# A change to a kernel

A Trainium2 kernel in Tile for eight cores. Each change is traced through the code before it is run; then its result is given, and at the end why.

## The inputs

From the reference program:

~~~python
kernel_name = 'mk_early_fusion_d1_tok_img1024_r4_0d92e9'
~~~

The reference program's inputs, by name, type and shape, before any split over the cores:

~~~text
x: bfloat16 [32, 3, 96, 96]
txt: bfloat16 [32, 77, 256]
L0_tok_ln1_g: bfloat16 [768]
L0_tok_ln1_b: bfloat16 [768]
L0_tok_W_proj: bfloat16 [768, 256]
L0_tok_b_proj: bfloat16 [256]
L0_tok_ln2_g: bfloat16 [256]
L0_tok_ln2_b: bfloat16 [256]
L0_tok_cls_token: bfloat16 [1, 1, 256]
L0_tok_pos_emb: bfloat16 [1, 37, 256]
L0_attn_Wq: bfloat16 [256, 256]
L0_attn_Wk: bfloat16 [256, 256]
L0_attn_Wv: bfloat16 [256, 256]
L0_attn_Wf1: bfloat16 [256, 32]
L0_attn_Wf2: bfloat16 [32, 256]
L0_attn_Wbeta: bfloat16 [256, 8]
L0_attn_Wog1: bfloat16 [256, 32]
L0_attn_Wog2: bfloat16 [32, 256]
L0_attn_norm_w: bfloat16 [256]
L0_attn_Wo: bfloat16 [256, 256]
L0_ffn_phi_w: bfloat16 [2048, 256]
L0_ffn_phi_b: bfloat16 [2048]
L0_ffn_expert_w: bfloat16 [64, 256, 256]
L0_ffn_expert_b: bfloat16 [64, 256]
~~~

## The kernel

This version passes the check below.

~~~python
import numpy as np
import ml_dtypes
import concourse.bass as bass
from concourse import mybir
from concourse.kernels.custom_comms.mesh import (
    tile_mesh_allgather_device,
    tile_mesh_alltoall_device,
)
BF = mybir.dt.bfloat16
F32 = mybir.dt.float32
U16 = mybir.dt.uint16
A = mybir.AluOpType
AF = mybir.ActivationFunctionType
GROUPS = [list(range(8))]
NT = 114
DBG = None
def input_shard_spec():
    ax = ("core_a", "core_b", "hbm")
    return {
        "x": (ax, None, None, None),
        "txt": (ax, None, None),
        "L0_ffn_expert_w": (ax, None, None),
        "L0_ffn_expert_b": (ax, None),
    }
def host_consts():
    p = np.arange(128)
    ident = np.eye(128)
    blk = (p[:, None] // 32 == p[None, :] // 32).astype(np.float64)
    blkm = blk / 32.0
    indp = (p[:, None] % 32 == p[None, :] % 32).astype(np.float64)
    indn = (p[:, None] // 32 == np.arange(4)[None, :]).astype(np.float64)
    id32 = (p[:, None] % 32 == np.arange(32)[None, :]).astype(np.float64)
    ones = np.ones((128, 128))
    perm = np.zeros((128, 128))
    for row in range(NT):
        tok = row + 1 if row < 36 else (0 if row == 36 else row)
        perm[row, tok] = 1.0
    cb = np.concatenate([ident, blk, blkm, indp, indn, id32, ones, perm], axis=1)
    s = (p % 16)[:, None]
    t = (np.arange(32) % 16)[None, :]
    lt = s < t
    same = [(s >> k) == (t >> k) for k in range(5)]
    ma = lt & same[1]
    mb = lt & same[2] & ~same[1]
    mc = lt & same[3] & ~same[2]
    md = lt & ~same[3]
    mq = (s <= np.arange(16)[None, :])
    cm = np.concatenate([ma, mb, mc, md, mq], axis=1).astype(np.uint16) * 0xFFFF
    cu = np.zeros((NT, 143))
    for tok in range(NT):
        c, t_ = divmod(tok, 16)
        if t_ <= 7:
            cu[tok, c * 17:c * 17 + 17] -= 1.0
            if c >= 1:
                cu[tok, 136 + c - 1] -= 1.0
        elif c < 7:
            cu[tok, 136 + c] -= 1.0
        cu[tok, c * 17 + 1 + t_:c * 17 + 17] += 1.0
    return cb.astype(ml_dtypes.bfloat16), cm.astype(np.uint16), cu.astype(np.float32)
def kernel(tc, ins, outs):
    nc = tc.nc
    pin = [True]
    class Ordered:
        def __init__(self, eng):
            self.eng = eng
        def __getattr__(self, name):
            f = getattr(self.eng, name)
            def call(*a, **k):
                ins = f(*a, **k)
                if pin[0]:
                    tc.keep_in_program_order(ins)
                return ins
            return call
    V, S, P, T = Ordered(nc.vector), Ordered(nc.scalar), Ordered(nc.gpsimd), Ordered(nc.tensor)
    out = outs[0][:, :, :]
    ins = {k: v[(slice(None),) * len(v.shape)] for k, v in ins.items()}
    cb_np, cm_np, cu_np = host_consts()
    cb_d = nc.inline_tensor(cb_np, name="cst_bf")
    cm_d = nc.inline_tensor(cm_np, name="cst_mask")
    cu_d = nc.inline_tensor(cu_np, name="cst_cum")
    def mm(o, l, r, start=True, stop=True):
        return T.matmul(o, l, r, start=start, stop=stop)
    tab = [None]
    def chain(ins):
        if tab[0] is not None:
            tc.add_manual_dep(ins.ins, tab[0].ins.name,
                              mybir.DependencyInfo(mybir.DependencyClass.NoSync, mybir.DependencyReason.DATA),
                              reason="table order")
        tab[0] = ins
        return ins
    def act(o, i, f, **k):
        ins = S.activation(o, i, f, **k)
        return ins if f in (AF.Copy, AF.Square) else chain(ins)
    def table(name):
        chain(S.preload_act_table_set(name))
    def tt(eng, o, a, b, op):
        return eng.tensor_tensor(o, a, b, op)
    TAGS = {"xsq": "bd11", "zt": "lm01", "zc": "rt", "zn": "uw00", "xnp": "re", "xr": "bd10", "gw": "bd00", "wpj": "bd01", "phn": "rtb1", "tcx": "lm10", "hp": "lm00", "pos": "tn001", "ad2": "tn011", "g2": "tn101", "adp": "tn111", "lnk0": "ltq00", "lnk1": "ltq10", "rk0": "tn002", "rk1": "tn012",
            "vc0": "uw10", "vc1": "uw11", "fm": "fm", "gm": "fm", "wk": "tn002", "wq": "tn012", "wv": "tn102", "wo": "tn112",
            "sp": "lm11", "csb": "x00", "txn": "uw01"}
    for h_ in "01":
        for n_, t_ in (("sqk", "sq"), ("pr", "sq"), ("bt", "bt"), ("t2", "bt")):
            TAGS[n_ + h_] = t_ + h_
        for n_ in ("lw0", "kn", "kb", "rt", "re"):
            TAGS[n_ + h_] = n_
        for b_ in "01":
            u_ = h_ + b_
            for n_, t_ in (("lny", "x"), ("bst", "x"), ("x", "x"), ("bs", "z"), ("sa", "uw"), ("z", "lm"), ("mt", "t2_"), ("y", "tn"), ("ysq", "u2"), ("ry", "ltq"), ("un", "u2")):
                for l_ in ("", "1", "2"):
                    TAGS[n_ + u_ + l_] = t_ + u_ + ("1" if t_ == "tn" else "")
    PERSIST = {"cb", "h0", "h1", "phT", "phbf", "eps5"}
    with tc.sbuf_pool(name="w", bufs=1) as wp, tc.psum_pool(name="ps", bufs=7) as pp, tc.psum_pool(name="pw", bufs=1) as pw:
      cur_pool = [None]
      def sb(shape, dt, name):
          pool = wp if name in PERSIST else cur_pool[0]
          return pool.tile(shape, dt, name=name, tag=TAGS.get(name, name))
      ap_cm = tc.sbuf_pool(name="a", bufs=1)
      cur_pool[0] = ap_cm.__enter__()
      if True:
        def bank(dt=F32, n=512):
            return pp.tile([128, n], dt, name="bank", tag="bank")
        table("natural_log_exp_and_others")
        warm_ps = pw.tile([128, 512], F32, name="warm")
        wz = wp.tile([128, 512], BF, name="wz")
        V.memset(wz[:], 0.0)
        def warm(n):
            for _ in range(n):
                mm(warm_ps[:], wz[:, 0:128], wz[:])
        xin = ins["x"]
        xr = sb([112, 2304], BF, "xr")
        wpj = sb([48, 16, 256], BF, "wpj")
        g1 = sb([48, 16], BF, "g1")
        b1 = sb([48, 16], BF, "b1")
        wsrc = ins["L0_tok_W_proj"].rearrange("(p q c) e -> c p q e", p=16, c=3)
        gsrc = ins["L0_tok_ln1_g"].rearrange("(p q c) -> c p q", p=16, c=3)
        bsrc = ins["L0_tok_ln1_b"].rearrange("(p q c) -> c p q", p=16, c=3)
        def ldx(eng, b, c):
            dst = xr[c * 16:c * 16 + 16, b * 576:b * 576 + 576].rearrange("p (h w) -> p h w", h=6)
            eng.dma_start(out=dst, in_=xin[b, c].rearrange("(h p) w -> p h w", p=16))
        gw = sb([112, 8, 260], BF, "gw")
        V.memset(xr[32:64, :], 0.0)
        with nc.allow_non_contiguous_dma("small strided gains"):
            for c in range(3):
                P.dma_start(out=g1[c * 16:c * 16 + 16], in_=gsrc[c])
            for c in range(3):
                nc.sync.dma_start(out=wpj[c * 16:c * 16 + 16], in_=wsrc[c])
            for k in range(9):
                ldx(nc.sync, k // 3, k % 3)
            for c in range(3):
                P.dma_start(out=b1[c * 16:c * 16 + 16], in_=bsrc[c])
            for k in range(9, 12):
                ldx(P, k // 3, k % 3)
        cb = sb([128, cb_np.shape[1]], BF, "cb")
        cm = sb([128, cm_np.shape[1]], U16, "cm")
        cu = sb([NT, 143], F32, "cu")
        nc.sync.dma_start(out=cb[:], in_=cb_d[:, :])
        ident = cb[:, 0:128]
        blk = cb[:, 128:256]
        blkm = cb[:, 256:384]
        indp = cb[:, 384:512]
        indn = cb[:, 512:516]
        id32 = cb[:, 516:548]
        ones = cb[:, 548:676]
        h0 = sb([128, 4, 256], BF, "h0")
        tcx = sb([78, 4, 256], BF, "tcx")
        nc.sync.dma_start(out=tcx[1:78], in_=ins["txt"].rearrange("b t d -> t b d"))
        def ldw(eng, name, key):
            t = sb([128, 2, ins[key].shape[1]], BF, name)
            eng.dma_start(out=t[:], in_=ins[key].rearrange("(k p) e -> p k e", p=128))
            return t
        pos = sb([72, 256], BF, "pos")
        pos0 = sb([1, 256], BF, "pos0")
        cls = sb([1, 256], BF, "cls")
        ad2 = sb([72, 256], BF, "ad2")
        g2 = sb([72, 256], BF, "g2")
        bpj = sb([1, 256], BF, "bpj")
        nc.sync.dma_start(out=bpj[:], in_=ins["L0_tok_b_proj"].unsqueeze(0))
        nc.sync.dma_start(out=pos0[:], in_=ins["L0_tok_pos_emb"][0, 0:1])
        nc.sync.dma_start(out=cls[:], in_=ins["L0_tok_cls_token"][0])
        P.dma_start(out=g2[:], in_=ins["L0_tok_ln2_g"].unsqueeze(0).to_broadcast([72, 256]))
        P.dma_start(out=pos[0:36], in_=ins["L0_tok_pos_emb"][0, 1:37])
        P.dma_start(out=pos[36:72], in_=ins["L0_tok_pos_emb"][0, 1:37])
        P.dma_start(out=ad2[:], in_=ins["L0_tok_ln2_b"].unsqueeze(0).to_broadcast([72, 256]))
        phn = sb([128, 16, 256], BF, "phn")
        nc.sync.dma_start(out=phn[:], in_=ins["L0_ffn_phi_w"].rearrange("(s p) d -> p s d", p=128))
        wf1 = ldw(nc.sync, "wf1", "L0_attn_Wf1")
        wf2 = sb([32, 256], BF, "wf2")
        wo2 = sb([32, 256], BF, "wo2")
        nc.sync.dma_start(out=wf2[:], in_=ins["L0_attn_Wf2"][:, :])
        wk = ldw(nc.sync, "wk", "L0_attn_Wk")
        wbt = ldw(nc.sync, "wbt", "L0_attn_Wbeta")
        nc.sync.dma_start(out=cu[:], in_=cu_d[:, :])
        wq = ldw(nc.sync, "wq", "L0_attn_Wq")
        nc.sync.dma_start(out=cm[:], in_=cm_d[:, :])
        wv = ldw(nc.sync, "wv", "L0_attn_Wv")
        wo1 = ldw(nc.sync, "wo1", "L0_attn_Wog1")
        nc.sync.dma_start(out=wo2[:], in_=ins["L0_attn_Wog2"][:, :])
        wo = ldw(nc.sync, "wo", "L0_attn_Wo")
        nw = sb([128, 2], BF, "nw")
        phb = sb([128, 16], BF, "phb")
        with nc.allow_non_contiguous_dma("small"):
            nc.sync.dma_start(out=nw[:], in_=ins["L0_attn_norm_w"].rearrange("(k p) -> p k", p=128))
            nc.sync.dma_start(out=phb[:], in_=ins["L0_ffn_phi_b"].rearrange("(s p) -> p s", p=128))
        on48 = sb([112, 1], F32, "on48")
        V.memset(on48[:], 1.0)
        eps5 = sb([128, 1], F32, "eps5")
        V.memset(eps5[:], 1e-5)
        epsk = sb([128, 1], F32, "epsk")
        V.memset(epsk[:], 1e-6)
        epsy = sb([128, 1], F32, "epsy")
        V.memset(epsy[:], 4e-6)
        sel = sb([2, 2, 72], BF, "sel")
        xT = sb([128, 2, 512], BF, "xT")
        RTB = [sb([128, 32, 128], BF, f"rtb{hh}") for hh in range(2)]
        V.memset(gw[32:64], 0.0)
        V.memset(gw[:, :, 256:260], 1.0)
        V.memset(xT[:], 0.0)
        g1f = sb([48, 16], F32, "g1f")
        gb = sb([48, 16, 2], BF, "gb")
        V.tensor_copy(g1f[:], g1[:])
        V.tensor_copy(gb[:, :, 1], g1[:])
        def rstd_of(var_ap, n, parts, name):
            l_ = sb([128, n], F32, name + "l")
            r = sb([128, n], F32, name)
            act(l_[0:parts, :], var_ap, AF.Ln, bias=eps5[0:parts])
            act(r[0:parts, :], l_[0:parts, :], AF.Exp, scale=-0.5)
            return r
        def normalise(src, dst, n, groups, name):
            stt_ = sb([128, groups, 6], F32, name + "st")
            mv = sb([128, groups, 2], F32, name + "mv")
            for b in range(groups):
                V.bn_stats(stt_[0:n, b, :], src[0:n, b, :])
            for b in range(groups):
                V.bn_aggr(mv[0:n, b, :], stt_[0:n, b, :])
            rs = rstd_of(mv[0:n, :, 1], groups, n, name + "rs")
            yield
            for b in range(groups):
                V.tensor_scalar(dst[0:n, b, :], src[0:n, b, :], mv[0:n, b, 0:1], rs[0:n, b:b + 1], A.subtract, A.mult)
        warm(9)
        order = [0, 8, 1, 9, 2, 10, 3, 11, 4, 12, 5, 13, 6, 14, 7, 15]
        for n_, q in enumerate(order):
            o = gw[(q // 8) * 64:(q // 8) * 64 + 48, q % 8, 0:256]
            if n_ % 3 < 2:
                V.tensor_scalar(o, wpj[:, q, :], g1f[:, q:q + 1], None, A.mult)
            else:
                act(o, wpj[:, q, :], AF.Copy, scale=g1f[:, q:q + 1])
            if n_ == 7:
                V.tensor_copy(gb[:, :, 0], b1[:])
        row_ps = bank()
        for q in range(16):
            mm(row_ps[0:2, 0:256], gb[:, q, :], wpj[:, q, :], start=(q == 0), stop=False)
        xsq = sb([112, 144, 8], BF, "xsq")
        xs1 = sb([112, 144], F32, "xs1")
        xq3 = xr[:].rearrange("p (t q) -> p t q", q=16)
        for b in range(4):
            bsl = slice(b * 576, b * 576 + 568)
            V.tensor_copy(xr[64:112, bsl], xr[0:48, b * 576 + 8:b * 576 + 576])
        zps = [bank(), bank()]
        for gp in range(2):
            for q in range(8):
                mm(zps[gp][0:72, 0:257], xr[:, gp * 1152 + q:gp * 1152 + 1152:16], gw[:, q, 0:257], start=(q == 0), stop=(q == 7))
        for gp in range(2):
            tsl = slice(gp * 72, gp * 72 + 72)
            tt(V, xsq[:, tsl], xq3[:, tsl, 0:8], xq3[:, tsl, 0:8], A.mult)
            V.tensor_reduce(xs1[:, tsl], xsq[:, tsl], mybir.AxisListType.X, A.add)
            if gp == 0:
                V.tensor_copy(sel[0:2, 0, :], cb[0:2, 0:1].to_broadcast([2, 72]))
                V.tensor_copy(sel[0:2, 1, :], cb[0:2, 1:2].to_broadcast([2, 72]))
        mm(row_ps[0:2, 0:256], cb[0:1, 0:2], bpj[:], start=False, stop=True)
        row = sb([2, 256], BF, "row")
        S.copy(row[:], row_ps[0:2, 0:256])
        csw = bank()
        for k in range(2):
            mm(csw[0:72, k * 256:k * 256 + 256], sel[:, k, :], row[:])
        csb = sb([72, 512], F32, "csb")
        S.copy(csb[:], csw[0:72, :])
        bw, cs = csb[:, 0:256], csb[:, 256:512]
        for gp in range(2):
            mm(zps[gp][0:72, 257:258], xs1[:, gp * 72:gp * 72 + 72], on48[:])
        tt(V, tcx[0:1], cls[:].unsqueeze(1).to_broadcast([1, 4, 256]), pos0[:].unsqueeze(1).to_broadcast([1, 4, 256]), A.add)
        txn = sb([78, 4, 256], BF, "txn")
        lnt = normalise(tcx, txn, 78, 4, "lnt")
        next(lnt)
        phT = sb([128, 2, 2048], BF, "phT")
        def phi_piece(k):
            kk, s8 = k // 2, k % 2
            tp = bank(BF, 1024)
            for s in range(8):
                T.transpose(tp[:, s * 128:s * 128 + 128], phn[:, s8 * 8 + s, kk * 128:kk * 128 + 128], ident)
            S.copy(phT[:, kk, s8 * 1024:s8 * 1024 + 1024], tp[:])
        P.memset(RTB[0][:], 0.0)
        vc = [sb([128, 32, 32], BF, f"vc{hh}") for hh in range(2)]
        for hh in range(2):
            P.memset(vc[hh][:], 0.0)
        hp = sb([72, 2, 256], BF, "hp")
        adp = sb([72, 256], BF, "adp")
        tt(P, adp[:], pos[:], ad2[:], A.add)
        wbe = sb([128, 2, 8, 32], BF, "wbe")
        for kk in range(2):
            P.tensor_copy(wbe[:, kk], wbt[:, kk, :].unsqueeze(2).to_broadcast([128, 8, 32]))
        nwf = sb([128, 2], F32, "nwf")
        P.tensor_copy(nwf[:], nw[:])
        phbf = sb([128, 16], F32, "phbf")
        P.tensor_copy(phbf[:], phb[:])
        wos = sb([128, 2, 256], BF, "wos")
        for hh in range(2):
            P.tensor_scalar(wos[:, hh, :], wo[:, hh, :], nwf[:, hh:hh + 1], None, A.mult)
        BD = {}
        for hh in range(2):
            for bp in range(2):
                bd_ = sb([128, 3, 16, 128], BF, f"bd{hh}{bp}")
                BD[(hh, bp)] = [bd_[:, k] for k in range(3)]
                if hh == 0:
                    for k in range(3):
                        P.memset(bd_[:, k], 0.0)
        zt = sb([72, 2, 256], F32, "zt")
        zc = sb([72, 2, 256], F32, "zc")
        zn = sb([72, 2, 256], BF, "zn")
        xnp = sb([72, 2, 256], BF, "xnp")
        mu1 = sb([72, 2, 2], F32, "mu1")
        nmu = sb([72, 2], F32, "nmu")
        var1 = sb([72, 2], F32, "var1")
        for gp in range(2):
            V.tensor_scalar(mu1[:, gp, :], zps[gp][0:72, 256:258], 1.0 / 768.0, None, A.mult)
        tt(V, var1[:], mu1[:, :, 0], mu1[:, :, 0], A.mult)
        tt(V, var1[:], mu1[:, :, 1], var1[:], A.subtract)
        rs1 = rstd_of(var1[:], 2, 72, "rs1")
        V.tensor_scalar(nmu[:], mu1[:, :, 0], -1.0, None, A.mult)
        for gp in range(2):
            V.scalar_tensor_tensor(zc[:, gp, :], cs, nmu[:, gp:gp + 1], zps[gp][0:72, 0:256], A.mult, A.add)
        list(lnt)
        for gp in range(2):
            V.scalar_tensor_tensor(zt[:, gp, :], zc[:, gp, :], rs1[0:72, gp:gp + 1], bw, A.mult, A.add)
        for kk in range(2):
            tp = bank(BF, 1024)
            for b in range(4):
                T.transpose(tp[:, b * 128:b * 128 + 78], txn[0:78, b, kk * 128:kk * 128 + 128], ident[0:78, 0:78])
            src = tp[:, 0:512].rearrange("p (b t) -> p b t", t=128)
            dst = xT[:, kk, :].rearrange("p (b t) -> p b t", t=128)
            (S.copy if kk else V.tensor_copy)(dst[:, :, 37:NT], src[:, :, 1:78])
            V.tensor_copy(dst[:, :, 0:1], src[:, :, 0:1])
        phi_piece(0)
        list(normalise(zt, zn, 72, 2, "ln0"))
        phi_piece(1)
        phi_piece(2)
        phi_piece(3)
        tt(V, zn[:], zn[:], g2[:].unsqueeze(1).to_broadcast([72, 2, 256]), A.mult)
        tt(V, hp[:], zn[:], adp[:].unsqueeze(1).to_broadcast([72, 2, 256]), A.add)
        list(normalise(hp, xnp, 72, 2, "lnp"))
        warm(4)
        for kk in range(2):
            tp = bank(BF, 1024)
            for gp in range(2):
                T.transpose(tp[:, gp * 72:gp * 72 + 72], xnp[0:72, gp, kk * 128:kk * 128 + 128], ident[0:72, 0:72])
            src = tp[:, 0:144].rearrange("p (b t) -> p b t", t=36)
            dst = xT[:, kk, :].rearrange("p (b t) -> p b t", t=128)[:, :, 1:37]
            S.copy(dst, src)
        pin[0] = False
        for b in range(4):
            nc.sync.dma_start(out=h0[0:36, b, :], in_=hp[(b % 2) * 36:(b % 2) * 36 + 36, b // 2, :])
        nc.sync.dma_start(out=h0[36:NT], in_=tcx[:])
        table("softplus")
        def lowrank_mid(w1, name):
            a = bank()
            for kk in range(2):
                mm(a[0:32, :], w1[:, kk, :], xT[:, kk, :], start=(kk == 0), stop=(kk == 1))
            m = sb([32, 512], BF, name)
            V.tensor_copy(m[:], a[0:32, :])
            return m
        def clear(bp, k):
            tc.keep_in_program_order(nc.vector.memset(BD[(1, bp)][k], 0.0))
        def proj(w, hh):
            r = bank()
            for kk in range(2):
                mm(r[:], w[:, kk, hh * 128:hh * 128 + 128], xT[:, kk, :], start=(kk == 0), stop=(kk == 1))
            return r
        fm = lowrank_mid(wf1, "fm")
        for k in range(3):
            clear(0, k)
        kps = [proj(wk, hh) for hh in range(2)]
        sp = sb([NT, 4, 256], F32, "sp")
        for bp in range(2):
            fz = bank()
            for i in range(2):
                b = bp * 2 + i
                mm(fz[0:NT, i * 256:i * 256 + 256], fm[:, b * 128:b * 128 + NT], wf2[:])
            act(sp[:, bp * 2:bp * 2 + 2, :].rearrange("p b e -> p (b e)"), fz[0:NT, :], AF.Softplus, scale=-1.0)
        table("silu_and_others")
        KS, Q2, BT, G2 = [None] * 2, [None] * 2, [None] * 2, [None] * 2
        SS = [None, None]
        bps, qps = [], []
        for hh in range(2):
            b_ = bank()
            for kk in range(2):
                mm(b_[:], wbe[:, kk, hh * 4:hh * 4 + 4, :], xT[:, kk, :], start=(kk == 0), stop=(kk == 1))
            bps.append(b_)
            ks = sb([128, 512], BF, f"ks{hh}")
            act(ks[:], kps[hh][:], AF.Silu)
            KS[hh] = ks
            sq = sb([128, 512], BF, f"sqk{hh}")
            tc.keep_in_program_order(tt(V, sq[:], ks[:], ks[:], A.mult))
            if hh == 0:
                clear(1, 0)
            else:
                clear(1, 1)
                clear(1, 2)
            bt = sb([128, 512], BF, f"bt{hh}")
            act(bt[:], bps[hh][:], AF.Tanh, scale=0.5)
            BT[hh] = bt
            qp = proj(wq, hh)
            q2 = sb([128, 32, 16], BF, f"q2{hh}")
            act(q2[:].rearrange("p c t -> p (c t)"), qp[:], AF.Silu)
            Q2[hh] = q2
            ss = bank()
            mm(ss[:], blk, sq[:])
            SS[hh] = ss
        table("natural_log_exp_and_others")
        def late_proj():
            table("silu_and_others")
            for hh in range(2):
                vp = proj(wv, hh)
                act(vc[hh][:, :, 16:32], vp[:].rearrange("p (c t) -> p c t", t=16), AF.Silu)
            gm = lowrank_mid(wo1, "gm")
            for hh in range(2):
                gz = bank()
                mm(gz[:], wo2[:, hh * 128:hh * 128 + 128], gm[:])
                g = sb([128, 512], BF, f"gt{hh}")
                act(g[:], gz[:], AF.Tanh, scale=0.5)
                G2[hh] = g
            table("natural_log_exp_and_others")
        BL, RT, VB, RQ, DI = {}, {}, {}, {}, {}
        def spread(dst, src, gsl, engs):
            for j in range(4):
                q = slice(32 * j, 32 * j + 32)
                o, i_ = gsl(dst[q, :, 32 * j:32 * j + 32]), gsl(src[q])
                e = engs[j]
                if e is S:
                    S.copy(o, i_)
                else:
                    e.tensor_copy(o, i_)
        def front(hh):
            el = sb([128, 32, 17], BF, f"el{hh}")
            er = sb([128, 32, 17], BF, f"er{hh}")
            dc = sb([128, 4, 7], BF, f"dc{hh}")
            ces = []
            for bp in range(2):
                ce = bank()
                for i in range(2):
                    mm(ce[:, i * 143:i * 143 + 143], sp[:, bp * 2 + i, hh * 128:hh * 128 + 128], cu[:])
                ces.append(ce[:, 0:286].rearrange("p (i c) -> p i c", i=2))
            lnk = sb([128, 512], F32, f"lnk{hh}")
            act(lnk[:], SS[hh][:], AF.Ln, bias=epsk[:])
            rk = sb([128, 512], BF, f"rk{hh}")
            act(rk[:], lnk[:], AF.Exp, scale=-0.5)
            for bp in range(2):
                eo = slice(bp * 16, bp * 16 + 16)
                act(el[:, eo, :].rearrange("p (i c) t -> p i (c t)", i=2), ces[bp][:, :, 0:136], AF.Exp, scale=-1.0)
                act(er[:, eo, :].rearrange("p (i c) t -> p i (c t)", i=2), ces[bp][:, :, 0:136], AF.Exp)
                act(dc[:, bp * 2:bp * 2 + 2, :], ces[bp][:, :, 136:143], AF.Exp)
            yield
            kn = sb([128, 32, 16], BF, f"kn{hh}")
            knf = kn[:].rearrange("p c t -> p (c t)")
            tt(V, knf, KS[hh][:], rk[:], A.mult)
            kb = sb([128, 32, 16], BF, f"kb{hh}")
            V.scalar_tensor_tensor(kb[:].rearrange("p c t -> p (c t)"), BT[hh][:], 1.0, knf, A.add, A.mult)
            yield
            V.tensor_scalar(er[:], er[:], 3e34, None, A.min)
            V.tensor_scalar(el[:], el[:], 3e34, None, A.min)
            bl = sb([128, 32, 48], BF, f"bl{hh}")
            rt = sb([128, 32, 32], BF, f"rt{hh}")
            rtb = RTB[hh]
            lw0 = sb([128, 32, 16], BF, f"lw0{hh}")
            tt(V, rt[:, :, 0:16], kn[:], er[:, :, 0:16], A.mult)
            tt(V, lw0[:], kb[:], el[:, :, 1:17], A.mult)
            pr = sb([128, 32, 16], BF, f"pr{hh}")
            tt(V, pr[:], lw0[:], rt[:, :, 0:16], A.mult)
            cps = bank()
            mm(cps[:], blk, pr[:].rearrange("p c t -> p (c t)"))
            tt(V, rt[:, :, 16:32], kn[:], er[:, :, 1:17], A.mult)
            RT[hh], BL[hh] = rt, bl
            spread(rtb, rt, lambda a: a, [V, S, V, S] if hh == 0 else [P] * 4)
            yield
            tt(V, bl[:, :, 0:16], kb[:], el[:, :, 0:16], A.mult)
            tt(P, bl[:, :, 32:48], Q2[hh][:], el[:, :, 1:17], A.mult)
            t2 = sb([128, 32, 16], BF, f"t2{hh}")
            tt(V, t2[:], cps[:].rearrange("p (c t) -> p c t", t=16), bl[:, :, 0:16], A.mult)
            tt(V, bl[:, :, 16:32], lw0[:], t2[:], A.subtract)
            yield
            re = sb([128, 4, 8, 32], BF, f"re{hh}")
            P.memset(re[:, :, 7, :], 0.0)
            tt(P, re[:, :, 0:7, :], rt[:].rearrange("p (b c) t -> p b c t", c=8)[:, :, 0:7, :],
               dc[:].unsqueeze(3).to_broadcast([128, 4, 7, 32]), A.mult)
            di = sb([128, 4, 7, 32], BF, f"di{hh}")
            for b in range(4):
                tt(P, di[:, b], id32.unsqueeze(1).to_broadcast([128, 7, 32]),
                   dc[:, b, :].unsqueeze(2).to_broadcast([128, 7, 32]), A.mult)
            DI[hh] = di
            if hh == 0:
                P.memset(RTB[1][:], 0.0)
            vb = sb([128, 32, 64], BF, f"vb{hh}")
            rq = sb([128, 32, 48], BF, f"rq{hh}")
            VB[hh], RQ[hh] = vb, rq
            V.transpose(vb[:, :, 0:32], vc[hh][:])
            yield
            V.transpose(vb[:, :, 32:64], bl[:, :, 0:32])
            yield
            V.transpose(rq[:, :, 0:32], re[:].rearrange("p b c t -> p (b c) t"))
        GN = [i * 8 + c for i in range(2) for c in range(7)]
        QS = [slice(32 * j, 32 * j + 32) for j in range(4)]
        YN = [sb([128, 4, NT], BF, f"yn{hh}") for hh in range(2)]
        def v7(ap):
            return ap.rearrange("p (i c) t -> p i c t", c=8)[:, :, 0:7, :]
        def g32(ps):
            return ps[:].rearrange("p (g t) -> p g t", t=32)
        def unit(hh, bp):
            g0 = bp * 16
            u = f"{hh}{bp}"
            B1, B2, B3 = BD[(hh, bp)]
            ltq = sb([128, 16, 48], BF, "ltq" + u)
            for i in range(2):
                ps = bank()
                for c in range(8):
                    g = i * 8 + c
                    mm(ps[:, c * 48:c * 48 + 48], RTB[hh][:, g0 + g, :], BL[hh][:, g0 + g, :])
                S.copy(ltq[:, i * 8:i * 8 + 8, :], ps[:, 0:384].rearrange("p (c t) -> p c t", t=48))
            ltu = ltq[:].bitcast(U16)
            lm = sb([128, 4, 16, 32], BF, "lm" + u)
            def msk(l):
                tt(V, lm[:, l].bitcast(U16), ltu[:, :, 0:32],
                   cm[:, 32 * l:32 * l + 32].unsqueeze(1).to_broadcast([128, 16, 32]), A.bitwise_and)
                return lm[:, l]
            yield
            la = msk(0)
            u2 = sb([128, 16, 32], BF, "u2" + u)
            tt(V, u2[:], id32.unsqueeze(1).to_broadcast([128, 16, 32]), la, A.subtract)
            lb = msk(1)
            t2_ = sb([128, 16, 32], BF, "t2_" + u)
            V.transpose(t2_[:], u2[:])
            spread(B1, lb, v7, [V] * 4)
            spread(B3, u2[:], lambda a: a, [V, V, V, S])
            lc = msk(2)
            spread(B2, lc, v7, [P] * 4)
            ld = msk(3)
            tcur = t2_
            for l, bl_ in ((1, B1), (2, B2)):
                ps = bank()
                for g in GN:
                    mm(ps[:, g * 32:g * 32 + 32], bl_[:, g, :], tcur[:, g, :])
                x = sb([128, 16, 32], BF, f"x{u}{l}")
                act(v7(x[:]), v7(g32(ps)), AF.Copy, scale=-1.0)
                yield
                if l == 1:
                    spread(B1, ld, v7, [P] * 4)
                ps2 = bank()
                mm(v7(g32(ps2)), ident, v7(tcur[:]), start=True, stop=False)
                for g in GN:
                    mm(ps2[:, g * 32:g * 32 + 32], B3[:, g, :], x[:, g, :], start=False, stop=(g == GN[-1]))
                tn = sb([128, 16, 32], BF, f"tn{u}{l}")
                S.copy(v7(tn[:]), v7(g32(ps2)))
                un = sb([128, 16, 32], BF, f"un{u}{l}")
                for i in range(2):
                    V.transpose(un[:, i * 8:i * 8 + 7, :], tn[:, i * 8:i * 8 + 7, :])
                spread(B3, un[:], v7, [V, S, V, S])
                tcur = tn
                yield
            uw = sb([128, 16, 64], BF, "uw" + u)
            z = sb([128, 16, 64], BF, "z" + u)
            for i in range(2):
                ps = bank()
                for c in range(8):
                    g = i * 8 + c
                    mm(ps[:, c * 64:c * 64 + 64], B3[:, g, :], VB[hh][:, g0 + g, :])
                S.copy(uw[:, i * 8:i * 8 + 8, :], ps[:].rearrange("p (c t) -> p c t", t=64))
            yield
            for i in range(2):
                ps = bank()
                for c in range(7):
                    g = i * 8 + c
                    mm(ps[:, c * 64:c * 64 + 64], B1[:, g, :], uw[:, g, :])
                S.copy(z[:, i * 8:i * 8 + 7, :], ps[:, 0:448].rearrange("p (c t) -> p c t", t=64))
            yield
            for i in range(2):
                ps = bank()
                for c in range(7):
                    g = i * 8 + c
                    mm(ps[:, c * 64:c * 64 + 64], B3[:, g, :], z[:, g, :])
                o = uw[:, i * 8:i * 8 + 7, :]
                tt(V, o, o, ps[:, 0:448].rearrange("p (c t) -> p c t", t=64), A.subtract)
            spread(B3, uw[:, :, 32:64], lambda a: a, [V, S, V, S])
            spread(B2, uw[:, :, 0:32], lambda a: a, [V, P, V, P])
            tt(V, RQ[hh][:, g0:g0 + 16, 32:48].bitcast(U16), ltu[:, :, 32:48],
               cm[:, 128:144].unsqueeze(1).to_broadcast([128, 16, 16]), A.bitwise_and)
            yield
            mt = sb([128, 16, 32], BF, "mt" + u)
            xq = sb([128, 16, 16], BF, "xq" + u)
            for i in range(2):
                ps = bank()
                for c in range(1, 8):
                    g = i * 8 + c
                    mm(ps[:, c * 48:c * 48 + 48], B3[:, g, :], RQ[hh][:, g0 + g, :])
                pv = ps[:, 0:384].rearrange("p (c t) -> p c t", t=48)
                tt(V, mt[:, i * 8 + 1:i * 8 + 7, :], DI[hh][:, bp * 2 + i, 1:7, :], pv[:, 1:7, 0:32], A.subtract)
                tt(V, xq[:, i * 8 + 1:i * 8 + 8, :], BL[hh][:, g0 + i * 8 + 1:g0 + i * 8 + 8, 32:48], pv[:, 1:8, 32:48], A.subtract)
            def cut(lo, hi):
                return lambda ap: ap.rearrange("p (i c) t -> p i c t", c=8)[:, :, lo:hi, :]
            spread(B1, mt, cut(1, 7), [V, P, V, P])
            bst = sb([128, 16, 32], BF, "bst" + u)
            bs = sb([128, 16, 32], BF, "bs" + u)
            ps = bank()
            for g in GN:
                mm(ps[:, g * 32:g * 32 + 32], B2[:, g, :], RQ[hh][:, g0 + g, 0:32])
            S.copy(v7(bst[:]), v7(g32(ps)))
            for i in range(2):
                V.transpose(bs[:, i * 8:i * 8 + 7, :], bst[:, i * 8:i * 8 + 7, :])
            op = bank()
            for g in range(16):
                mm(op[:, g * 16:g * 16 + 16], B2[:, g, :], RQ[hh][:, g0 + g, 32:48], start=(g == 0), stop=False)
            yield
            sall = sb([128, 2, 8, 32], BF, "sa" + u)
            bsv = bs[:].rearrange("p (i c) t -> p i c t", c=8)
            P.tensor_copy(sall[:, :, 1, :], bsv[:, :, 0, :])
            sp_ = sall[:].rearrange("p i c t -> p (i c) t")
            for c in range(2, 8):
                ps = bank()
                for i in range(2):
                    prev = bsv[:, i, 0, :] if c == 2 else sall[:, i, c - 1, :]
                    mm(ps[:, i * 32:i * 32 + 32], B1[:, i * 8 + c - 1, :], prev)
                tt(V, sall[:, :, c, :], ps[:, 0:64].rearrange("p (i t) -> p i t", t=32), bsv[:, :, c - 1, :], A.add)
                if c == 4:
                    spread(B3, sp_, cut(1, 5), [P, S, P, S])
                yield
            spread(B3, sp_, cut(5, 8), [V, S, V, S])
            for c in range(1, 8):
                for i in range(2):
                    g = i * 8 + c
                    mm(op[:, g * 16:g * 16 + 16], B3[:, g, :], xq[:, g, :], start=False, stop=(g == 15))
            y = sb([128, 256], BF, f"y{u}")
            V.scalar_tensor_tensor(y[:], G2[hh][:, bp * 256:bp * 256 + 256], 1.0, op[:, 0:256], A.add, A.mult)
            ysq = sb([128, 256], BF, f"ysq{u}")
            tt(V, ysq[:], y[:], y[:], A.mult)
            yield
            ys = bank()
            mm(ys[:, 0:256], blkm, ysq[:])
            lny = sb([128, 256], F32, f"lny{u}")
            act(lny[:], ys[:, 0:256], AF.Ln, bias=epsy[:])
            ry = sb([128, 256], BF, f"ry{u}")
            act(ry[:], lny[:], AF.Exp, scale=-0.5)
            y4 = y[:].rearrange("p (b t) -> p b t", t=128)
            r4 = ry[:].rearrange("p (b t) -> p b t", t=128)
            yo = YN[hh][:, bp * 2:bp * 2 + 2, :]
            tt(V, yo[:, :, 0:36], y4[:, :, 1:37], r4[:, :, 1:37], A.mult)
            tt(V, yo[:, :, 36:37], y4[:, :, 0:1], r4[:, :, 0:1], A.mult)
            tt(V, yo[:, :, 37:NT], y4[:, :, 37:NT], r4[:, :, 37:NT], A.mult)
        def step(*gens):
            live = False
            for g_ in gens:
                if next(g_, 0) is None:
                    live = True
            return live
        f0, f1 = front(0), front(1)
        ua, ub, uc_, ud = unit(0, 0), unit(0, 1), unit(1, 0), unit(1, 1)
        step(f0)
        step(f1)
        step(f0)
        step(f0)
        step(f0)
        step(ua, ub)
        late_proj()
        step(f0)
        step(ua, ub)
        step(f0)
        step(f1)
        step(ua, ub)
        step(f0)
        step(f1)
        step(ua, ub)
        step(f1)
        step(ua, ub)
        step(uc_, ud)
        while step(ua, ub, f1, uc_, ud):
            pass
        h1 = sb([128, 4, 256], F32, "h1")
        for b in range(4):
            ps = bank()
            for hh in range(2):
                mm(ps[0:NT, 0:256], YN[hh][:, b, :], wos[:, hh, :], start=(hh == 0), stop=(hh == 1))
            tt(V, h1[0:NT, b, :], ps[0:NT, 0:256], h0[0:NT, b, :], A.add)
        if DBG:
            DBG(nc, "h1", h1[:])
        ap_cm.__exit__(None, None, None)
        fp_cm = tc.sbuf_pool(name="f", bufs=1, reuse_waits="tile")
        cur_pool[0] = fp_cm.__enter__()
        ew = sb([128, 8, 2, 256], BF, "ew")
        nc.sync.dma_start(out=ew[:], in_=ins["L0_ffn_expert_w"].rearrange("n (k p) h -> p n k h", p=128))
        eb = sb([1, 8, 256], BF, "eb")
        nc.sync.dma_start(out=eb[:], in_=ins["L0_ffn_expert_b"].unsqueeze(0))
        x2 = sb([128, 4, 256], BF, "x2")
        list(normalise(h1, x2, NT, 4, "ln2"))
        x2T = sb([128, 2, 4, NT], BF, "x2T")
        for kk in range(2):
            tp = bank(BF, 1024)
            for b in range(4):
                T.transpose(tp[:, b * 128:b * 128 + NT], x2[0:NT, b, kk * 128:kk * 128 + 128], ident[0:NT, 0:NT])
            src = tp[:, 0:512].rearrange("p (b t) -> p b t", t=128)[:, :, 0:NT]
            if kk == 0:
                V.tensor_copy(x2T[:, kk], src)
            else:
                S.copy(x2T[:, kk], src)
        ET = sb([128, 16, 4, NT], BF, "ET")
        XS = [sb([128, 8, 256], BF, f"XS{z}") for z in range(2)]
        XR = [sb([128, 8, 256], BF, f"XR{z}") for z in range(2)]
        order = [list(range(0, 16, 2)), list(range(1, 16, 2))]
        seq = order[0] + order[1]
        def logits(s):
            ps = bank()
            for kk in range(2):
                mm(ps[:, 0:456], phT[:, kk, s * 128:s * 128 + 128], x2T[:, kk].rearrange("p b t -> p (b t)"), start=(kk == 0), stop=(kk == 1))
            act(ET[:, s].rearrange("p b t -> p (b t)"), ps[:, 0:456], AF.Exp, bias=phbf[:, s:s + 1])
            return ps
        def dispatch(s, ps):
            for b in range(4):
                mm(ps[0:NT, 456 + b * 4:456 + b * 4 + 4], ET[:, s, b, :], indn)
            tps = bank(BF, 1024)
            for b in range(4):
                T.transpose(tps[0:NT, b * 128:b * 128 + 128], ET[:, s, b, :], ident)
            rd = sb([128, 16], F32, f"rd{s % 3}")
            V.reciprocal(rd[0:NT], ps[0:NT, 456:472])
            dt_ = sb([128, 512], BF, f"dt{s % 3}")
            tt(V, dt_[0:NT].rearrange("p (n k) -> p n k", k=32), tps[0:NT, 0:512].rearrange("p (n k) -> p n k", k=32),
               rd[0:NT].unsqueeze(2).to_broadcast([NT, 16, 32]), A.mult)
            return dt_
        def pool_x(s, dt_):
            px = bank()
            for b in range(4):
                mm(px[:, 0:256], dt_[0:NT, b * 128:b * 128 + 128], x2[0:NT, b, :], start=(b == 0), stop=(b == 3))
            S.copy(XS[s % 2][:, s // 2, :], px[:, 0:256])
        pend = []
        lg = logits(seq[0])
        for k, s in enumerate(seq):
            nx = logits(seq[k + 1]) if k < 15 else None
            pend.append((s, dispatch(s, lg)))
            lg = nx
            if len(pend) == 2:
                pool_x(*pend.pop(0))
            if k == 8:
                tile_mesh_alltoall_device(tc, XR[0][:], XS[0][:], replica_groups=GROUPS)
        pool_x(*pend.pop(0))
        tile_mesh_alltoall_device(tc, XR[1][:], XS[1][:], replica_groups=GROUPS)
        sC = bank()
        for s in range(16):
            mm(sC[:, 0:456], indp, ET[:, s].rearrange("p b t -> p (b t)"), start=(s == 0), stop=(s == 15))
        lnC = sb([128, 456], F32, "lnC")
        act(lnC[:], sC[:, 0:456], AF.Ln)
        rC = sb([128, 456], BF, "rC")
        act(rC[:], lnC[:], AF.Exp, scale=-1.0)
        for s in seq:
            ev = ET[:, s].rearrange("p b t -> p (b t)")
            tt(V, ev, ev, rC[:], A.mult)
        table("exp_and_others")
        YT = [sb([128, 256], BF, f"YT{z}") for z in range(2)]
        YG = [sb([128, 8, 256], BF, f"YG{z}") for z in range(2)]
        mhalf = sb([128, 1], F32, "mhalf")
        P.memset(mhalf[:], -0.5)
        def experts(z):
            xs_ps = bank()
            for r in range(8):
                mm(xs_ps[:, 0:256], ident, XR[z][:, r, :], start=(r == 0), stop=(r == 7))
            xc = sb([128, 256], F32, f"xc{z}")
            V.tensor_scalar(xc[:], xs_ps[:, 0:256], -33000.0, 65000.0, A.max, A.min)
            st3 = sb([128, 6], F32, f"st3{z}")
            mv3 = sb([128, 2], F32, f"mv3{z}")
            V.bn_stats(st3[:], xc[:])
            V.bn_aggr(mv3[:], st3[:])
            rs3 = sb([128, 1], F32, f"rs3{z}")
            P.tensor_scalar(rs3[:], mv3[:, 1:2], 1e-5, None, A.add)
            P.tensor_tensor(rs3[:], rs3[:], mhalf[:], A.pow)
            nb3 = sb([128, 1], F32, f"nb3{z}")
            V.scalar_tensor_tensor(nb3[:], mv3[:, 0:1], -1.0, rs3[:], A.mult, A.mult)
            xh = sb([128, 256], BF, f"xh{z}")
            act(xh[:], xc[:], AF.Tanh, scale=rs3[:], bias=nb3[:])
            xhT = sb([128, 2, 128], BF, f"xhT{z}")
            tp = bank(BF, 1024)
            for kk in range(2):
                T.transpose(tp[:, kk * 128:kk * 128 + 128], xh[:, kk * 128:kk * 128 + 128], ident)
            V.tensor_copy(xhT[:].rearrange("p k t -> p (k t)"), tp[:, 0:256])
            ps = bank()
            for j in range(4):
                q = slice(32 * j, 32 * j + 32)
                n = z * 4 + j
                for kk in range(2):
                    mm(ps[q, 0:256], xhT[:, kk, 32 * j:32 * j + 32], ew[:, n, kk, :], start=(kk == 0), stop=False)
                mm(ps[q, 0:256], ones[0:1, 0:32], eb[0:1, n, :], start=False, stop=True)
            V.tensor_copy(YT[z][:], ps[:, 0:256])
            tile_mesh_allgather_device(tc, YG[z][:], YT[z][:], "R p f -> S p R f", replica_groups=GROUPS)
        experts(0)
        experts(1)
        OS = sb([128, 4, 256], BF, "OS")
        V.memset(OS[:], 0.0)
        yb = [bank() for _ in range(4)]
        for z in range(2):
            for b in range(4):
                for s8 in range(8):
                    mm(yb[b][0:NT, 0:256], ET[:, s8 * 2 + z, b, :], YG[z][:, s8, :], start=(z == 0 and s8 == 0), stop=(z == 1 and s8 == 7))
                if z == 1:
                    tt(V, OS[0:NT, b, :], yb[b][0:NT, 0:256], h1[0:NT, b, :], A.add)
        OG = sb([128, 8, 1024], BF, "OG")
        tile_mesh_allgather_device(tc, OG[:], OS[:].rearrange("p b d -> p (b d)"), "R p f -> S p R f", replica_groups=GROUPS)
        og = OG[:].rearrange("p r (b d) -> p (r b) d", d=256)
        od = out.rearrange("n t d -> t n d")
        nc.scalar.dma_start(out=od[1:37], in_=og[0:36])
        nc.scalar.dma_start(out=od[0:1], in_=og[36:37])
        nc.sync.dma_start(out=od[37:76], in_=og[37:76])
        nc.sync.dma_start(out=od[76:NT], in_=og[76:NT])
        fp_cm.__exit__(None, None, None)
~~~

## The check

Each version is built for the chip and then run in the instruction-level simulator with its race detector on. The run must end, and the outputs must be finite and agree with the reference within bounds. A version can fail by a data race, a semaphore race, a deadlock, NaN or inf, wrong values, a read of memory that it has not written, or a refusal by the build. The simulator fills memory that was never written with NaN and refuses most reads of bytes that still belong to an earlier tile. Tile gives a tile its slot at its first write; tiles of one tag take their slots in the order in which the code first writes them, while other ready work may be reordered; a deadlock over slots is found when the kernel is built. The race detector takes semaphore waits and drains, with what follows from them, as order. Queue order serves between TensorE's matmuls and transposes, except in the row-tile case below; on another engine it does not order a compute instruction's write after an earlier compute instruction's read, whatever the distance. It also counts as data races, when nothing orders them, two engines on one PSUM bank and 32-partition quadrant, reads included; two matmuls from different row tiles of one tiling mode into one bank and quadrant; and two Pool instructions in which different Q7 cores both read or both write the same 16 partitions, the cores being counted from each operand's start partition. A wait on an engine's compute instruction covers its earlier compute instructions. Most reads of SBUF or PSUM bytes last written under another tensor's name are refused, padding included.

## Change 1, to the kernel above

~~~diff
--- before.py
+++ after.py
@@ -664,19 +664,18 @@
         step(f0)
         step(f0)
         step(f0)
-        step(ua, ub)
         late_proj()
         step(f0)
         step(ua, ub)
+        step(f1)
+        step(f1)
         step(f0)
         step(f1)
-        step(ua, ub)
+        step(uc_, ud)
         step(f0)
-        step(f1)
-        step(ua, ub)
-        step(f1)
         step(ua, ub)
         step(uc_, ud)
+        step(ua, ub)
         while step(ua, ub, f1, uc_, ud):
             pass
         h1 = sb([128, 4, 256], F32, "h1")
~~~

### Trace

1. The diff has one hunk, in the driver that steps the generators.
   - It drops the first `step(ua, ub)`, so `late_proj()` now comes before any unit work.
   - It adds two `step(f1)` after the first remaining `step(ua, ub)`.
   - It puts a `step(uc_, ud)` where a `step(ua, ub)` stood.
   - It drops a later `step(f1)`, `step(ua, ub)` and `step(f1)`, and adds a `step(ua, ub)` before the `while`.
   - No tile, shape, engine or index is altered. Only the order in which segments enter the program changes, which touches shared tags (`kn`, `kb`, `rt`, `re`, `lw0`, `uw10`, `uw11`, `tn012`, `lm11`, `rtb1`) and the seven `bank` slots.

2. The new order, with segment numbers, is: f0.1, f1.1, f0.2, f0.3, f0.4, late_proj, f0.5, ua/ub.1, f1.2, f1.3, f0.6, f1.4, uc/ud.1, f0.7, ua/ub.2, uc/ud.2, ua/ub.3. Each front has six yields, hence seven segments. Loop trip n then runs ua(3+n), f1(4+n) and uc(2+n). Front 1 finishes in trip 3.

3. Does any generator meet a missing dictionary entry or an unwritten tile? uc.1 uses `RTB[hh][:, g0 + g, :], BL[hh][:, g0 + g, :]`. `BL[1]` is set in f1.3. Columns 0:16, 16:32 and 32:48 are written in f1.4, which stands just before uc.1. `RTB[1]` is cleared by `P.memset(RTB[1][:], 0.0)` in f0.5, and its diagonal blocks are filled in f1.3, after the clear. Had f1.3 come before f0.5, the clear would have wiped the blocks; it does not.

4. `VB[hh]` is needed in unit segment 6. uc.6 is in trip 4, while f1.5 and f1.6 are in trips 1 and 2, so all 64 columns exist. `RQ[1]` and `DI[1]` are set in f1.5. Columns 0:32 of `RQ[1]` are written in f1.7, trip 3; uc.9, the reader, is in trip 7. For head 0, f0.6 and f0.7 both precede ua.3, long before ua.6 (trip 3) and ua.9 (trip 6).

5. Are there slot cycles on the fronts' shared tags, each with one slot?
   - `kn1` and `kb1` are first written in f1.2. The last reads of `kn0` and `kb0` are in f0.3 and f0.4.
   - `rt1` is written in f1.3; `rt0` is last read by the `re` product in f0.5.
   - `lw01` is written in f1.3; `lw00` is last read in f0.4.
   - `re1` is written in f1.5 (trip 1); `re0` is last read by the transpose in f0.7.
   - Every old reader stands earlier in code, so no release waits on a later instruction.

6. Next come tags shared between fronts and units.
   - `rk1` holds `tn012` until f1.2; ub writes its `tn` of that tag in segment 5, trip 2.
   - `vc0` holds `uw10` until f0.5.
   - `vc1` holds `uw11` until f1.5 in trip 1, and ud writes `uw11` in segment 6, trip 4.
   - `sp` holds `lm11`, last read in f1.1, before ud.2.
   - `lnk1` holds `ltq10`, finished in f1.1, before uc.1.
   - `wv` holds `tn102` until `late_proj`.
   - `t21` takes `bt1` in f1.4 after f1.2 has read `BT[1]`. `pr1` takes `sq1` in f1.3, after the early norm matmul.
   
   All are ordered forward.

7. Could the closer pacing run out of PSUM banks? The lag of uc behind ua is now one segment. `op` lives from segment 9 to the tail, so four `op` tiles can be open together. A segment's other bank is consumed within it, leaving three slots for those. `cps` of front 1 lives from f1.3 to f1.4, with only f0.6 between, which uses no bank. Four open `op` tiles were also reachable with the old lag of four. Seven slots suffice, and no bank waits on code after its own first write.

8. Do activation tables shift? `chain` follows code order. Both front segment 1 parts (Ln, Exp) precede `late_proj`, which selects `silu_and_others` and then restores `table("natural_log_exp_and_others")`. Unit segments before the tail use only `AF.Copy` and `S.copy`. The Trainium skill (ScalarE: Activation LUTs) says copy is filler in every set. The tail's Ln and Exp come afterwards.

9. Pool work: f1.3's `[P] * 4` spread writes diagonal blocks after the memset, and cores differ by operand start. The Trainium skill (GPSIMD Engine Reference) says program order is not a barrier there, so a wait is required. Both accesses hit the tile `RTB[1]`, so the tracked write-after-write dependency supplies it. The read of `rt1` by that spread and by `re1` stays in the order f1.3, f1.5. Whether a wait falls between those two reads is not visible in the printed lines; a small doubt remains.

10. Weighing: every producer precedes its consumer, each shared tag passes forward, and bank demand is unchanged at its peak. The riskiest new access is uc.1 reading `BL[1]` and `RTB[1]` so early; the added `step(f1)` calls with f1.4 ahead of it close that. A pass is forecast, with a Pool ordering race as the leading alternative.

Verdict before the run: it passes the check (chance of passing: 88 in 100).

### Result

The version passed the check.

## Why change 1 passed

A near version read memory that it had not written, or went out of bounds:

~~~text
concourse.bass_interp.WorkerFailure: Worker process crashed during simulation: 1 (exit code 1), 2 (exit code 1), 3 (exit code 1), 4 (exit code 1), 5 (exit code 1), 6 (exit code 1), 7 (exit code 1), 8 (exit code 1)
Worker 1 raised RuntimeError: Attempt to read data for sbuf tensor rq0_654 (id: 123) accessed memory that's partially uninitialized
(The other workers' errors are in this exception's `raised`, and on stderr.)
~~~

From that version to this one:

~~~diff
--- before.py
+++ after.py
@@ -665,13 +665,13 @@
         step(f0)
         step(f0)
-        step(ua, ub)
         late_proj()
         step(f0)
         step(ua, ub)
+        step(f1)
+        step(f1)
         step(f0)
         step(f1)
-        step(f1)
-        step(f1)
         step(uc_, ud)
+        step(f0)
         step(ua, ub)
         step(uc_, ud)
~~~

The place that could break most easily is the count of `step(f0)`. `front` has six yields, so seven steps are needed. `while step(ua, ub, f1, uc_, ud):` does not include f0, so nothing later completes it.

This version steps f0 seven times. The seventh, the `step(f0)` after `step(uc_, ud)`, runs `V.transpose(rq[:, :, 0:32], re[:]...)`.

The near version had only six: one at the start, three, one after `late_proj()` and one before the f1 steps. That transpose was therefore never emitted for head 0. Columns 32:48 of `rq0` are still written by `tt(V, RQ[hh][:, g0:g0 + 16, 32:48].bitcast(U16), ...)` in unit segment 8, so the tile was only partly filled. This fits the message "sbuf tensor rq0_654 ... partially uninitialized". The message names no instruction; the reader is likely segment 9's `mm(ps[:, c * 48:c * 48 + 48], B3[:, g, :], RQ[hh][:, g0 + g, :])`.

The near-version diff adds exactly that one `step(f0)`; of its other edits, one moves two `step(f1)` earlier, and one drops the `step(ua, ub)` before `late_proj()`, which the `while` makes up. The deciding rule comes from the code: a generator outside the drain loop must be stepped once per segment. Front 1 may be short before the loop, because the loop finishes it.

On a chip. No chip run of this version is shown, and a pass in the simulator leaves that open.

The trace in hindsight. The forecast was right. Steps 2 and 4 decided it: six yields, seven segments, f0.7 listed, and both f0.6 and f0.7 before ua.3, well ahead of ua.9 in trip 6. Step 10 ranked `BL[1]` and `RTB[1]` as riskiest, and nowhere was it said that the `while` omits f0, which is the point the near version broke on. Step 9 left open whether a wait separates the two Pool reads of `rt1`, a point resting on builder waits not printed; the run reports no race there, which settles it for this program in the simulator only.

To carry over. When the explicit steps of interleaved generators are reordered, count each generator's steps against its yields plus one, first for any generator that the closing drain loop leaves out, and check what its last segment writes.
